# A change to a kernel

A Trainium2 kernel in raw Bass. Each change is traced through the code before it is run; then its result is given, and at the end why.

## The inputs

From the reference program:

~~~python
kernel_name = 'mk_flamingo_gated_d1_seqx_r4_48e99e'
~~~

The reference program's inputs, by name, type and shape:

~~~text
x: float32 [4, 1024, 256]
ctx_1024: float32 [4, 77, 256]
_lenS2: int32 [4]
g_xattn: float32 [1]
g_ffn: float32 [1]
L0_xattn_W: float32 [256, 256]
L0_xattn_b: float32 [256]
L0_ffn_router_w: float32 [8, 256]
L0_ffn_w_gate: float32 [8, 512, 256]
L0_ffn_w_up: float32 [8, 512, 256]
L0_ffn_w_down: float32 [8, 256, 512]
~~~

## The kernel

This version passes the check below. Parts that the changes do not touch are left out, as marked.

~~~python
import concourse.bass as bass
from concourse import mybir
from contextlib import ExitStack
F32 = mybir.dt.float32
F32R = mybir.dt.float32r
F16 = mybir.dt.float16
BF16 = mybir.dt.bfloat16
I32 = mybir.dt.int32
U32 = mybir.dt.uint32
ALU = mybir.AluOpType
ACT = mybir.ActivationFunctionType
AX = mybir.AxisListType
P = 128
BATCH, SEQ, D = 4, 1024, 256
CTX = 77
NE, HID, TOPK = 8, 512, 2
N = BATCH * SEQ
DC, HC = D // P, HID // P
G = 4
GROUPS = N // (G * P)
NT = N // P
QT = SEQ // P
KR = 96
RW = NE + 1
OW = D + RW
EPS = 1e-5
MASKED = -float(2 ** 100)
PT = 2 * P
PAIRS = (TOPK * N - NE) // PT + NE
LEAST = TOPK * N // PT
TILES = 2 * PAIRS
UNITS = TOPK * NT
CU = TOPK * G
CHUNK = 2 * CU
ROW = D + NE
CW = D
XR = 4
AHEAD = XR
DOWN = 2 * HID
HALVES, HW = DC, DOWN + HC // DC * D
PARTS = 4
PW = HALVES * HW // PARTS
HALF = HID // 2
DW = HC // DC * D
XS = 5
RANKS = G * NE
COUNTS, LIST = 2 * RANKS, P
def moe_flamingo(nc, x, xT, ctx_rows, ctxT, lens, g_x, g_f, w_rows, wT, b_row, b_col, router, weights, out):
    xn_rows = nc.dram_tensor("xn_rows", (N + P, ROW), F32, kind="Internal").ap()
    es = ExitStack()
    with es:
        def sb(name, shape, dt=F32, stack=es):
            return stack.enter_context(nc.sbuf_tensor(name, shape, dt))
        def pb(name, shape, stack):
            return stack.enter_context(nc.psum_tensor(name, shape, F32))
        def sem(name):
            return es.enter_context(nc.semaphore(name))
# ... lines 58 to 66 left out
        ex = sb("ex", [P, 2, G, CTX], F32, a)
        ctxT_sb = sb("ctxT_sb", [P, DC, BATCH * CTX], F32, a)
        wT_sb = sb("wT_sb", [P, DC, OW], F32, a)
        qrow = sb("qrow", [G, BATCH, SEQ // G], BF16, a)
        qpos = sb("qpos", [G, SEQ // G], F16, a)
        krow = sb("krow", [G, BATCH, G * KR], BF16, a)
        squares = sb("squares", [P, G, D], F32, a)
        squares2 = sb("squares2", [P, G, D], F32, a)
        brow = sb("brow", [CTX, D], F32, a)
        bias = sb("bias", [CTX, OW], F32, a)
        kr = sb("kr", [CTX + NE, BATCH, D], F32, a)
        w_sb = sb("w_sb", [P, DC, D], F32, a)
        vw = sb("vw", [CTX, BATCH, OW], F32, a)
        krT = sb("krT", [P, BATCH, DC, KR], F32, a)
        bcol = sb("bcol", [P, DC], F32, a)
        kst = sb("kst", [CTX + NE, BATCH, 6], F32, a)
        kmv = sb("kmv", [CTX + NE, BATCH, 2], F32, a)
        lens_i = sb("lens_i", [G, BATCH], I32, a)
        lens_f = sb("lens_f", [G, BATCH], F32, a)
        graw = sb("graw", [P, 2], F32, a)
        kpos = sb("kpos", [G, G, KR], F32, a)
        tri = sb("tri", [P, P], BF16, a)
        ones = sb("ones", [P, P], BF16, a)
# ... lines 90 to 96 left out
        ssq = sb("ssq", [P, 2, 2 * G], F32, a)
        mx = sb("mx", [P, 2, G], F32, a)
        ve = sb("ve", [P, 2, 2 * G], F32, a)
# ... lines 100 to 139 left out
        J = sb("J", [1, PAIRS], F32, a)
# ... lines 141 to 152 left out
        S = pb("S", [P, 2, 512], a)
        ET = pb("ET", [P, 512], a)
        L = pb("L", [P, 512], a)
        O = pb("O", [P, G // 2, 512], a)
        M = pb("M", [P, 512], a)
        W = pb("W", [P, 512], a)
# ... lines 159 to 166 left out
        XT = pb("XT", [P, DC, PT], es)
        GT = pb("GT", [P, 2, 512], es)
        UP = pb("UP", [P, 2, 512], es)
        Y = pb("Y", [P, 2, 512], es)
# ... lines 171 to 184 left out
        krT_copied = sem("krT_copied")
# ... lines 186 to 189 left out
        vw_copied = sem("vw_copied")
        gates_ready = sem("gates_ready")
        raw_loaded = sem("raw_loaded")
        dve_steps = sem("dve_steps")
        pool_steps = sem("pool_steps")
        scores_ready = sem("scores_ready")
        negmean_ready = sem("negmean_ready")
        ssq_ready = sem("ssq_ready")
        var_ready = sem("var_ready")
        ln_ready = sem("ln_ready")
        rsqrt_ready = sem("rsqrt_ready")
        negmax_ready = sem("negmax_ready")
# ... lines 202 to 205 left out
        rows_added = sem("rows_added")
# ... lines 207 to 244 left out
        x_loaded = [sem(f"x_loaded{i}") for i in range(3)]
# ... lines 246 to 251 left out
        KEYS, GATES, ROUTER, VALUES = 16 * 2, 16 * 2, 16 * 2, 16 * 2
        def slot_of(g):
            return g % XS * G
        def rows(g, t):
            return xg[:, slot_of(g) + t]
        def gate_up_of(e, q):
            return raw[:, bass.ds(e, 1), :].rearrange("p e (h n) -> p (e h) n", h=HALVES)[:, :, 0:DOWN].rearrange(
                "p h (w n) -> p h w n", w=2)[:, :, :, q * HALF:(q + 1) * HALF]
        def down_of(e):
            return raw[:, bass.ds(e, 1), :].rearrange("p e (h n) -> p (e h) n", h=HALVES)[:, :, DOWN:HW]
        def each_pair(eng, turn):
            with eng.Fori(0, LEAST // XR) as i:
                carried = None
                for s in range(XR):
                    carried = turn(XR * i + s, s, i, carried)
            used = eng.value_load(pairs_used[:], min_val=LEAST, max_val=PAIRS)
            def rest(j, carried):
                if j < PAIRS:
                    with eng.If(used > j):
                        rest(j + 1, turn(j, j % XR, j // XR, carried, PAIRS - 1 - j))
            rest(LEAST, None)
            return used
        block = es.enter_context(nc.Block())
        @block.sync
        def _(sp):
# ... lines 277 to 280 left out
            def load_x(g):
                sp.dma_start(xg[:, slot_of(g):slot_of(g) + G], x_v[:, g * G:(g + 1) * G, :]
                             ).then_inc(x_loaded[g % 3], 16)
            def load_xT(g):
                sp.dma_start(xTg[:, g % 2], xT_v[:, :, g * G * P:(g + 1) * G * P]).then_inc(xT_loaded[g % 2], 16)
            def load_weights(e, parts):
                if 0 < e < 4 and parts[0] == 0:
                    sp.wait_ge(raw_loaded, 16 * PARTS * e)
                for part in parts:
                    sp.dma_start(raw[:, e, part * PW:(part + 1) * PW],
                                 weights[e].rearrange("p h n -> p (h n)")[:, part * PW:(part + 1) * PW]
                                 ).then_inc(raw_loaded, 16)
            def store_xn(g):
                sp.wait_ge(rows_ready, g + 1)
                sp.dma_start(xn_v[:, g * G:(g + 1) * G, :], pay[:, g % 2]).then_inc(xn_stored[g % 2], 16)
# ... lines 296 to 306 left out
            load_x(1)
            sp.wait_ge(scores_ready, 1)
            load_xT(2)
            load_x(2)
            sp.wait_ge(scores_ready, 2)
            load_xT(3)
            sp.wait_ge(ssq_ready, 1)
            load_x(3)
            for g in range(4, 6):
                sp.wait_ge(scores_ready, g - 1)
                load_xT(g)
            for k in range(GROUPS):
                sp.wait_ge(rows_added, (k + 1) * G)
                sp.dma_start(out_v[:, k * G:(k + 1) * G, :], xg[:, slot_of(k):slot_of(k) + G]
                             ).then_inc(x2_stored[k % 2], 16)
                if k > 0:
                    store_xn(k - 1)
                if k + 4 < GROUPS:
                    if k > 0:
                        sp.wait_ge(x2_stored[(k - 1) % 2], 16 * ((k - 1) // 2 + 1))
                    sp.wait_ge(ssq_ready, k + 2)
                    load_x(k + 4)
                if k + 6 < GROUPS:
                    sp.wait_ge(scores_ready, k + 5)
                    load_xT(k + 6)
                if k >= GROUPS // 2:
                    e, part = divmod(PARTS // 2 * (k - GROUPS // 2), PARTS)
# ... lines 334 to 347 left out
            def rest(j):
                if j + AHEAD < PAIRS:
                    with sp.If(used > j):
                        sp.wait_ge(tile_loaded[(j + AHEAD) % XR], 32 * ((j + AHEAD) // XR + 1))
                        rest(j + 1)
# ... lines 353 to 356 left out
        def _(pool):
            gp = nc.gpsimd
            exact = dict(allow_small_or_imprecise_dtypes=True)
            gp.memset(ones[:], 1.0).then_inc(ones_ready, 1)
            gp.memset(ident[:], 1.0)
            gp.memset(kpos[:], -1.0).then_inc(pool_consts, 1)
# ... lines 363 to 392 left out
            def step(ins):
                done[0] += 1
                ins.then_inc(pool_steps, 1)
                pool.wait_ge(pool_steps, done[0])
            def normed_rows(k):
                q = k % 2
                pool.wait_ge(bias2_ready, k + 1)
                if k >= 2:
                    pool.wait_ge(xn_stored[q], 16 * (k // 2))
                for t in range(G):
                    gp.tensor_scalar(pay[:, q, t, 0:D], rows(k, t), rstd2[:, q, t:t + 1], nmr2[:, q, t:t + 1],
                                     ALU.mult, ALU.add)
            def routed(k):
                q = k % 2
                pool.wait_ge(chosen, k + 1)
                gp.tensor_tensor(picks[:, k], oh[:, k, 0], oh[:, k, 1], ALU.add).then_inc(picks_ready, 1)
                pool.wait_ge(gap_exp_ready, k + 1)
                gp.tensor_scalar(ed1[:], ed[:, q], 1.0, None, ALU.add).then_inc(gap_sum_ready, 1)
                if k == GROUPS - 1:
                    return
# ... lines 413 to 415 left out
                if k > 0:
                    pool.wait_ge(carry_ready, k)
                gp.tensor_tensor(carry[:, k + 1], carry[:, k], npicks[:], ALU.add).then_inc(carry_ready, 1)
            def weighed(k):
                q = k % 2
                both = [P, TOPK, G, NE]
                pool.wait_ge(share_ready, k + 1)
                step(gp.tensor_scalar(wk[:, 0], rw[:], gates[:, 1:2], None, ALU.mult))
                step(gp.tensor_tensor(wk[:, 1], wk[:, 0], ed[:, q], ALU.mult))
                step(gp.tensor_tensor(cw[:], oh[:, k], wk[:].unsqueeze(3).to_broadcast(both), ALU.mult))
                gp.tensor_tensor(pay[:, q, :, CW:ROW], cw[:, 0], cw[:, 1], ALU.add).then_inc(rows_ready, 1)
            for k in range(GROUPS):
                routed(k)
                normed_rows(k)
                weighed(k)
            def gather(j, t):
                s = j % XR
                if j >= XR:
                    pool.wait_ge(y_ready, 2 * (j - XR) + t + 1 + Y_READY0)
                gp.indirect_dma_start(out=xt[:, 2 * s + t, :], out_offset=None, in_=xn_rows,
                                      in_offset=bass.IndirectOffsetOnAxis(ap=idx[:, 2 * j + t:2 * j + t + 1], axis=0)
                                      ).then_inc(tile_loaded[s], 16)
            def add(j, t):
                pool.wait_ge(y_added, 16 * (2 * j + t) + Y_ADDED0)
                pool.wait_ge(y_ready, 2 * j + t + 1 + Y_READY0)
                gp.indirect_dma_start(
                    out=out, out_offset=bass.IndirectOffsetOnAxis(ap=idx[:, 2 * j + t:2 * j + t + 1], axis=0),
                    in_=y[:, j % 2, t, :], in_offset=None, compute_op=ALU.add).then_inc(y_added, 16)
            pool.wait_ge(idx_ready, 1)
            pool.wait_ge(pads_stored, 16)
# ... lines 446 to 457 left out
            def rest(j):
                if j < PAIRS:
                    with pool.If(used > j):
                        for t in range(2):
                            add(j, t)
                            if j + AHEAD < PAIRS:
                                gather(j + AHEAD, t)
                        rest(j + 1)
            rest(LEAST)
        @block.scalar
        def _(act):
            def load(dst, src, done):
                act.dma_start(dst, src).then_inc(done, 16)
            load(lens_i[:], lens.to_broadcast([G, BATCH]), lens_loaded)
            load(graw[:, 0:1], g_x.to_broadcast([P, 1]), gates_loaded)
# ... lines 473 to 476 left out
            load(ctxT_sb[:], ctxT.rearrange("(c p) k -> p c k", p=P), values_loaded)
            load(brow[:], b_row.to_broadcast([CTX, D]), bias_loaded)
            act.wait_ge(gates_loaded, GATES)
            nc.scalar.activation(gates[:], graw[:], ACT.Tanh).then_inc(gates_ready, 1)
            nc.scalar.preload_act_table_set("natural_log_exp_and_others")
            act.wait_ge(krT_ready, 1)
            nc.scalar.copy(krT[:, 0, :, 0:CTX + NE],
                           M[:, 0:DC * KR].rearrange("p (c k) -> p c k", c=DC)[:, :, 0:CTX + NE]).then_inc(krT_first, 1)
            def sum_squares(g, tiles):
                act.wait_ge(x_loaded[g % 3], 16 * (g // 3 + 1))
                act.wait_ge(negmean_ready, g + 1)
                for t in tiles:
                    last = nc.scalar.activation(squares[:, t], rows(g, t), ACT.Square, bias=negmean[:, g % 2, t:t + 1],
                                                accum_out=ssq[:, g % 2, t:t + 1])
                if t == G - 1:
                    last.then_inc(ssq_ready, 1)
            def sum_squares2(k):
                act.wait_ge(negmean2_ready, k + 1)
                for t in range(G):
                    act.wait_ge(rows_added, k * G + t + 1)
                    last = nc.scalar.activation(squares2[:, t], rows(k, t), ACT.Square, bias=negmean2[:, k % 2, t:t + 1],
                                                accum_out=ssq[:, k % 2, G + t:G + t + 1])
                last.then_inc(ssq2_ready, 1)
            def inverse_sqrt(n):
                act.wait_ge(var_ready, n + 1)
                nc.scalar.activation(lnv[:], ve[:, n % 2], ACT.Ln).then_inc(ln_ready, 1)
                act.wait_ge(ln_ready, n + 1)
                nc.scalar.activation(rt0[:], lnv[:], ACT.Exp, scale=-0.5).then_inc(rsqrt_ready, 1)
            def exponentials(g):
                q = g % 2
                act.wait_ge(negmax_ready, g + 1)
                for t in range(G):
                    last = nc.scalar.activation(ex[:, q, t], S[:, q, t * KR:t * KR + CTX], ACT.Exp,
                                                bias=nb[:, q, t:t + 1], scale=rt[:, q, t:t + 1],
                                                accum_out=rs[:, q, t:t + 1])
                last.then_inc(exp_ready, 1)
            def copy_expT(g):
                act.wait_ge(expT_ready, g + 1)
                nc.scalar.copy(eT[:], ET[0:CTX, :]).then_inc(expT_copied, 1)
            def exp_gap(k):
                act.wait_ge(gap_ready, k + 1)
                nc.scalar.activation(ed[:, k % 2], dl[:], ACT.Exp, scale=float(D) ** 0.5).then_inc(gap_exp_ready, 1)
            every, front, back = range(G), range(G // 2), range(G // 2, G)
            sum_squares(0, every)
            act.wait_ge(wr_ready, 1)
            nc.scalar.copy(wT_sb[:, :, D:OW], L[:, 0:DC * RW].rearrange("p (c k) -> p c k", c=DC)).then_inc(wr_copied, 1)
            inverse_sqrt(0)
            exponentials(0)
            sum_squares(1, front)
            copy_expT(0)
            sum_squares(1, back)
            inverse_sqrt(1)
            exponentials(1)
            copy_expT(1)
            for k in range(GROUPS):
                n = k + 2
                sum_squares2(k)
                if k == 0:
                    sum_squares(n, every)
                inverse_sqrt(n)
                if n + 1 < GROUPS:
                    sum_squares(n + 1, front)
                if n < GROUPS:
                    exponentials(n)
                exp_gap(k)
                if n + 1 < GROUPS:
                    sum_squares(n + 1, back)
                if n < GROUPS:
                    copy_expT(n)
            def weights_of(j):
                return act.value_load(pair_expert[0:1, bass.ds(j, 1)], min_val=0, max_val=NE - 1)
            def cut_gate_up(j, e, q):
                act.wait_ge(up_ready, 2 * j + q - 1)
                nc.scalar.copy(gu[:, 0, q], gate_up_of(e, q)).then_inc(gu_high[q], 1)
            def cut_down(j, e, b):
                act.wait_ge(down_ready, 2 * j - 2 + DOWN0)
                nc.scalar.copy(dn[:, 0, b], down_of(e)).then_inc(dn_high, 1)
            def tile_highs(j, b):
                act.wait_ge(xT_ready, j + 1)
                nc.scalar.copy(xtT[:, b, 0], XT[:]).then_inc(x_high, 1)
            def silu(j, q):
                act.wait_ge(gate_ready, 2 * j + q + 1)
                act.wait_ge(hid_low, 2 * j + q - 1 + LOW0)
                nc.scalar.activation(hid[:, q].rearrange("p h t -> p (h t)"), GT[:, q], ACT.Silu).then_inc(silu_ready, 1)
            def hid_highs(j, q):
                act.wait_ge(hid_ready, 2 * j + q + 1 + HID0)
                nc.scalar.copy(hT[:, 0, 2 * q:2 * q + 2], hid[:, q]).then_inc(hid_high, 1)
            def weigh(j, s, e):
                for t in range(2):
                    act.wait_ge(y_added, 32 * j + 16 * t - 48 + Y_ADDED0)
                    act.wait_ge(down_ready, 2 * j + t + 1 + DOWN0)
                    nc.scalar.mul(y[:, s % 2, t], Y[:, t, 0:D], xt[:, 2 * s + t, bass.ds(e + CW, 1)]).then_inc(y_ready, 1)
            nc.scalar.preload_act_table_set("silu_and_others")
            act.wait_ge(tables_ready, 1)
            e = act.value_load(pair_expert[0:1, 0:1], min_val=0, max_val=NE - 1)
            act.wait_ge(raw_loaded, 16 * PARTS * (e + 1))
            act.sem_inc(passed_act)
            for q in range(2):
# ... lines 575 to 578 left out
            silu(0, 0)
            def turn(j, s, i, known=None, behind=2):
                e, e1 = known or (weights_of(j), weights_of(j + 1) if behind > 0 else None)
                e2 = None
                if behind > 0:
                    act.wait_ge(raw_loaded, 16 * PARTS * (e1 + 1))
                    cut_gate_up(j + 1, e1, 0)
                hid_highs(j, 0)
# ... lines 587 to 600 left out
        def _(dve):
# ... lines 602 to 604 left out
            def per_expert(a):
                return a.unsqueeze(2).to_broadcast([P, G, NE])
            v.memset(ve[:], 1.0).then_inc(setup_steps, 1)
            dve.wait_ge(lens_loaded, 16)
            v.tensor_copy(lens_f[:], lens_i[:]).then_inc(setup_steps, 1)
            dve.wait_ge(setup_steps, 2)
            dve.wait_ge(mask_steps, 3)
            for b in range(BATCH):
                ts(krow[:, b], kpos[:].rearrange("p t k -> p (t k)"), lens_f[:, b:b + 1], MASKED, ALU.is_ge, ALU.mult)
                ts(qrow[:, b], qpos[:], lens_f[:, b:b + 1], None, ALU.is_ge).then_inc(masks_ready, 1)
            steps = [0]
            def mark(ins):
                steps[0] += 1
                ins.then_inc(dve_steps, 1)
                return steps[0]
            def after(step):
                dve.wait_ge(dve_steps, step)
# ... lines 622 to 625 left out
            for b in range(1, BATCH):
                measured = mark(v.bn_stats(kst[:, b], kr[:, b]))
            after(averaged)
            ts(kr[:, 0], kr[:, 0], kmv[:, 0, 0:1], None, ALU.subtract).then_inc(keys_centred, 1)
            after(measured)
            for b in range(1, BATCH):
                averaged = mark(v.bn_aggr(kmv[:, b], kst[:, b]))
            after(averaged)
            for b in range(1, BATCH):
                ts(kr[:, b], kr[:, b], kmv[:, b, 0:1], None, ALU.subtract).then_inc(keys_centred, 1)
            dve.wait_ge(pool_consts, 4)
            def by_tile(g):
                return S[:, g % 2, 0:G * KR].rearrange("p (t k) -> p t k", t=G)
            def negated_means(g):
                dve.wait_ge(scores_ready, g + 1)
                ts(negmean[:, g % 2], by_tile(g)[:, :, CTX + NE], -1.0 / D, None, ALU.mult).then_inc(negmean_ready, 1)
            def maxima(g):
                return mark(v.tensor_reduce(mx[:, g % 2], by_tile(g)[:, :, 0:CTX], axis=AX.X, op=ALU.max))
            def router_part(g):
                return mark(v.tensor_copy(sr[:, g % 2], by_tile(g)[:, :, CTX:CTX + RW]))
            def first_variances(g):
                dve.wait_ge(ssq_ready, g + 1)
                ts(ve[:, g % 2, 0:G], ssq[:, g % 2, 0:G], float(D) * EPS, None, ALU.add).then_inc(var_ready, 1)
            def refine(n):
                q = n % 2
                dve.wait_ge(rsqrt_ready, n + 1)
                after(mark(stt(out=rt0v[:], in0=rt0[:], scalar=-0.5, in1=ve[:, q], op0=ALU.mult, op1=ALU.mult)))
                after(mark(tt(out=rt0c[:], in0=rt0v[:], in1=rt0[:], op=ALU.mult)))
                after(mark(stt(out=rt[:, q], in0=rt0c[:], scalar=1.5, in1=rt0[:], op0=ALU.add, op1=ALU.mult)))
            def negated_maxima(g):
                q = g % 2
                stt(out=nb[:, q], in0=mx[:, q], scalar=-1.0, in1=rt[:, q, 0:G],
                    op0=ALU.mult, op1=ALU.mult).then_inc(negmax_ready, 1)
            def reciprocal_sums(g):
                dve.wait_ge(exp_ready, g + 1)
                return mark(v.reciprocal(rg[:, g % 2], rs[:, g % 2]))
            def share(k):
                dve.wait_ge(gap_sum_ready, k + 1)
                v.reciprocal(rw[:], ed1[:]).then_inc(share_ready, 1)
            def own_ranks(k):
                dve.wait_ge(ranks_ready, k + 1)
                at = k % 2 * RANKS
                ranks = L[:, at:at + RANKS].rearrange("p (t e) -> p t e", t=G)
                return mark(tt(out=po[:], in0=oh[:, k], in1=ranks.unsqueeze(1).to_broadcast(both), op=ALU.mult))
            def unit_ranks(k, own):
                after(own)
                with nc.allow_low_precision(reason="whole numbers below 2**24, summed in float32"):
                    return mark(v.tensor_reduce(rank[:, k * CU:(k + 1) * CU].rearrange("p (c t) -> p c t", c=TOPK),
                                                po[:], axis=AX.X, op=ALU.add))
            def low_bits(k, ranked):
                after(ranked)
                return mark(v.tensor_single_scalar(low_i[:], rank[:, k * CU:(k + 1) * CU], P - 1, ALU.bitwise_and))
            def low_places(k, masked):
                after(masked)
                v.tensor_copy(low[:, k * CU:(k + 1) * CU], low_i[:]).then_inc(places_ready, 1)
            def at_lows(k, units):
                if k < 0:
                    return
                dve.wait_ge(places_ready, k + 1)
                for u in units:
                    n = k * G + u % G
                    last = ts(at_low[:, k * CU + u], iota_p[:], low[:, k * CU + u:k * CU + u + 1], code[:, n:n + 1],
                              ALU.is_equal, ALU.mult)
                if u == CU - 1:
                    last.then_inc(low_ready, 1)
            def values(b):
                dve.wait_ge(vw_ready, b + 1)
                stt(out=vw[:, b], in0=W[0:CTX, 0:OW], scalar=gates[0:CTX, 0:1], in1=bias[:],
                    op0=ALU.mult, op1=ALU.add).then_inc(vw_copied, 1)
            negated_means(0)
            router_part(0)
            reduced = maxima(0)
            for b, bank in enumerate((ET, O[:, 0], O[:, 1]), 1):
                dve.wait_ge(krT_ready, b + 1)
                v.tensor_copy(krT[:, b, :, 0:CTX + NE],
                              bank[:, 0:DC * KR].rearrange("p (c k) -> p c k", c=DC)[:, :, 0:CTX + NE]).then_inc(krT_copied, 1)
            first_variances(0)
            dve.wait_ge(gates_ready, 1)
            dve.wait_ge(bias_loaded, 16)
            ts(bias[:, 0:D], brow[:], gates[0:CTX, 0:1], None, ALU.mult)
            refine(0)
            after(reduced)
            negated_maxima(0)
            negated_means(1)
            router_part(1)
            reduced = maxima(1)
            dve.wait_ge(bias_ready, 1)
            after(mark(ts(bias[:, D:OW], M[0:CTX, 0:RW], gates[0:CTX, 0:1], None, ALU.mult)))
            values(0)
            inverted = reciprocal_sums(0)
            first_variances(1)
            values(1)
            refine(1)
            after(reduced)
            negated_maxima(1)
            for k in range(GROUPS):
                q, n = k % 2, k + 2
                more = n < GROUPS
                dve.wait_ge(attn_ready, k + 1)
                after(inverted)
                def add_rows(t):
                    return stt(out=rows(k, t), in0=O[:, t // 2, t % 2 * D:(t % 2 + 1) * D], scalar=rg[:, q, t:t + 1],
                               in1=rows(k, t), op0=ALU.mult, op1=ALU.add)
                scaled = mark(tt(out=lg0[:], in0=M[:, 0:G * RW].rearrange("p (t e) -> p t e", t=G),
                                 in1=rg[:, q].unsqueeze(2).to_broadcast([P, G, RW]), op=ALU.mult))
                add_rows(0).then_inc(rows_added, 1)
                after(scaled)
                summed = mark(tt(out=lg1[:], in0=lg0[:], in1=sr[:, q], op=ALU.add))
                add_rows(1).then_inc(rows_added, 1)
                after(summed)
                ts(negmean2[:, q], lg1[:, :, NE], -1.0 / D, None, ALU.mult).then_inc(negmean2_ready, 1)
                add_rows(2).then_inc(rows_added, 1)
                add_rows(3).then_inc(rows_added, 1)
                behind = -1 if k == GROUPS - 1 else k - 2
                at_lows(behind, range(0, 2))
                if k == 0:
                    negated_means(n)
                    reciprocal_sums(1)
                else:
                    share(k - 1)
                if n + 1 < GROUPS:
                    negated_means(n + 1)
                if more:
                    reduced = maxima(n)
                    router_part(n)
                if k > 0:
                    own = own_ranks(k - 1)
                    at_lows(behind, range(2, 3))
                    ranked = unit_ranks(k - 1, own)
                    at_lows(behind, range(3, 4))
                    masked = low_bits(k - 1, ranked)
                    at_lows(behind, range(4, 5))
                    low_places(k - 1, masked)
                dve.wait_ge(ssq2_ready, k + 1)
                if more:
                    dve.wait_ge(ssq_ready, n + 1)
                    ts(ve[:, q], ssq[:, q], float(D) * EPS, None, ALU.add).then_inc(var_ready, 1)
                else:
                    ts(ve[:, q, G:2 * G], ssq[:, q, G:2 * G], float(D) * EPS, None, ALU.add).then_inc(var_ready, 1)
                at_lows(behind, range(5, 8))
                if k < 2:
                    values(k + 2)
                refine(n)
                if more:
                    after(reduced)
                    negated_maxima(n)
                logits = mark(tt(out=lg[:], in0=lg1[:, :, 0:NE], in1=per_expert(rt[:, q, G:2 * G]), op=ALU.mult))
                root = mark(ts(rstd2[:, q], rt[:, q, G:2 * G], float(D) ** 0.5, None, ALU.mult))
                after(logits)
                for t in range(G):
                    last = v.max(m8[:, t], lg[:, t])
                largest = mark(last)
                after(root)
                tt(out=nmr2[:, q], in0=negmean2[:, q], in1=rstd2[:, q], op=ALU.mult).then_inc(bias2_ready, 1)
                after(largest)
                tt(out=dl[:], in0=m8[:, :, 1], in1=m8[:, :, 0], op=ALU.subtract).then_inc(gap_ready, 1)
                for t in range(G):
                    last = v.max_index(mi[:, t], m8[:, t], lg[:, t])
                after(mark(last))
                tt(out=oh[:, k], in0=iota_e[:].unsqueeze(1).unsqueeze(1).to_broadcast(both),
                   in1=mi[:, :, 0:TOPK].rearrange("p t e -> p e t").unsqueeze(3).to_broadcast(both),
                   op=ALU.is_equal).then_inc(chosen, 1)
                if more:
                    inverted = reciprocal_sums(n)
                else:
                    at_lows(k - 1, range(CU))
            last_group = GROUPS - 1
            share(last_group)
            dve.wait_ge(chosen, GROUPS)
            ranked = unit_ranks(last_group, own_ranks(last_group))
            masked = low_bits(last_group, ranked)
            high_bits = mark(v.tensor_single_scalar(high[:], rank[:], P.bit_length() - 1, ALU.logical_shift_right))
            low_places(last_group, masked)
            dve.wait_ge(counts_ready, 1)
            counted = mark(ts(nti[:], L[:, COUNTS:COUNTS + NE], float(PT - 1), None, ALU.add))
            at_lows(last_group, range(0, 1))
            after(counted)
# ... lines 803 to 838 left out
            after(shifted)
            stt(out=idx[:], in0=size[:], scalar=-1.0, in1=shift[:], op0=ALU.add, op1=ALU.add).then_inc(idx_ready, 1)
            after(mark(tt(out=past[:], in0=J[:].unsqueeze(2).to_broadcast([1, PAIRS, NE]),
                          in1=cum[0:1, :].unsqueeze(1).to_broadcast([1, PAIRS, NE]), op=ALU.is_ge)))
            after(mark(v.tensor_reduce(tex[:], past[:], axis=AX.X, op=ALU.add)))
            ts(pairs_used[:], cum[0:1, NE - 1:NE], 0.5, None, ALU.mult)
            ts(pair_expert[:], tex[:], float(NE - 1), None, ALU.min).then_inc(tables_ready, 1)
            dve.wait_ge(tables_ready, 1)
            def low_of(out, whole, high):
                return tt(out=out, in0=whole, in1=high.bitcast(F32), op=ALU.subtract)
            def weights_of(j):
                return dve.value_load(pair_expert[0:1, bass.ds(j, 1)], min_val=0, max_val=NE - 1)
            def cut_gate_up(j, e, q):
                dve.wait_ge(gu_high[q], j + 1)
                low_of(gu[:, 1, q], gate_up_of(e, q), gu[:, 0, q]).then_inc(gu_low[q], 1)
            def cut_down(j, e, b):
                dve.wait_ge(dn_high, j + 1)
                low_of(dn[:, 1, b], down_of(e), dn[:, 0, b]).then_inc(dn_low, 1)
            def tile_lows(j, b):
                dve.wait_ge(x_high, j + 1)
                low_of(xtT[:, b, 1], XT[:], xtT[:, b, 0]).then_inc(x_low, 1)
            def gate_up(j, q):
                dve.wait_ge(silu_ready, 2 * j + q + 1 + SILU0)
                dve.wait_ge(up_ready, 2 * j + q + 1)
                wide = hid[:, q].rearrange("p h t -> p (h t)")
                tt(out=wide, in0=wide, in1=UP[:, q], op=ALU.mult).then_inc(hid_ready, 1)
            def hid_lows(j, q):
                dve.wait_ge(hid_high, 2 * j + q + 1)
                low_of(hT[:, 1, 2 * q:2 * q + 2], hid[:, q], hT[:, 0, 2 * q:2 * q + 2]).then_inc(hid_low, 1)
# ... lines 868 to 872 left out
            cut_down(0, e, 0)
            def turn(j, s, i, e=None, behind=2):
                gate_up(j, 0)
                if behind > 0:
# ... lines 877 to 882 left out
                hid_lows(j, 1)
                if behind > 0:
                    cut_gate_up(j + 1, e1, 1)
                    cut_down(j + 1, e1, (s + 1) % 2)
            each_pair(dve, turn)
        @block.tensor
        def _(pe):
            mm = nc.tensor.matmul
            def keep_busy(count):
                for _ in range(count):
                    mm(W[:], ones[:], ones[:].unsqueeze(1).to_broadcast([P, G, P]), start=True, stop=True)
            pe.wait_ge(ones_ready, 1)
            keep_busy(20)
            pe.wait_ge(pool_consts, 2)
            def transpose_keys(b, bank):
                pe.wait_ge(keys_centred, b + 1)
                for c in range(DC):
                    last = nc.tensor.transpose(bank[:, c * KR:c * KR + CTX + NE], kr[:, b, c * P:(c + 1) * P],
                                               ident[0:CTX + NE, 0:CTX + NE])
                last.then_inc(krT_ready, 1)
            def scores(g):
                q, b = g % 2, g * G // QT
                pe.wait_ge(masks_ready, b + 1)
                pe.wait_ge(xT_loaded[q], 16 * (g // 2 + 1))
                if b > 0:
                    pe.wait_ge(krT_copied, b)
                if g >= 2:
                    pe.wait_ge(exp_ready, g - 1)
                at = g * G * P % SEQ // G
                mm(S[:, q, 0:G * KR], qrow[:, b, at:at + P], krow[:, b], start=True, stop=True)
                for t in range(G):
                    for c in range(DC):
                        last = mm(S[:, q, t * KR:(t + 1) * KR], xTg[:, q, c, t * P:(t + 1) * P], krT[:, b, c, :],
                                  start=False, stop=(c == DC - 1), skip_group_check=True)
                last.then_inc(scores_ready, 1)
            keep_busy(4)
            transpose_keys(0, M)
            keep_busy(3)
            pe.wait_ge(pool_consts, 3)
            pe.wait_ge(krT_first, 1)
            scores(0)
            for b, bank in enumerate((ET, O[:, 0], O[:, 1]), 1):
                transpose_keys(b, bank)
            pe.wait_ge(router_loaded, ROUTER)
            routerT = krT[:, 0, :, CTX:CTX + RW]
            for dc in range(DC):
                for c in range(DC):
                    last = mm(L[:, dc * RW:(dc + 1) * RW], w_sb[:, c, dc * P:(dc + 1) * P], routerT[:, c],
                              start=(c == 0), stop=(c == DC - 1))
            last.then_inc(wr_ready, 1)
            keep_busy(4)
            scores(1)
            for c in range(DC):
                last = mm(M[0:CTX, 0:RW], bcol[:, c:c + 1].to_broadcast([P, CTX]), routerT[:, c], start=(c == 0), stop=(c == DC - 1))
            last.then_inc(bias_ready, 1)
            pe.wait_ge(values_loaded, VALUES)
            pe.wait_ge(wr_copied, 1)
            def values(b):
                if b > 0:
                    pe.wait_ge(vw_copied, b)
                for c in range(DC):
                    last = mm(W[0:CTX, 0:OW], ctxT_sb[:, c, b * CTX:(b + 1) * CTX], wT_sb[:, c], start=(c == 0), stop=(c == DC - 1))
                last.then_inc(vw_ready, 1)
            values(0)
            pe.wait_ge(krT_copied, BATCH - 1)
            def transpose_exp(g):
                pe.wait_ge(exp_ready, g + 1)
                for t in range(G):
                    last = nc.tensor.transpose(ET[0:CTX, t * P:(t + 1) * P], ex[:, g % 2, t], ident[:])
                last.then_inc(expT_ready, 1)
            def attention(g):
                b = g * G // QT
                pe.wait_ge(expT_copied, g + 1)
                for t in range(G):
                    keys = eT[:, t * P:(t + 1) * P]
                    mm(M[:, t * RW:(t + 1) * RW], keys, vw[:, b, D:OW], start=True, stop=True)
                    last = mm(O[:, t // 2, t % 2 * D:(t % 2 + 1) * D], keys, vw[:, b, 0:D], start=True, stop=True)
                last.then_inc(attn_ready, 1)
            def ranks(k):
                pe.wait_ge(picks_ready, k + 1)
                at = k % 2 * RANKS
                to = L[:, at:at + RANKS].rearrange("p (t e) -> p t e", t=G)
                mm(to, ones[:], carry[:, k].unsqueeze(1).to_broadcast([P, G, NE]), start=True, stop=False)
                for t in range(G - 1):
                    mm(to[:, t + 1:G], ones[:], picks[:, k, t:t + 1].to_broadcast([P, G - 1 - t, NE]),
                       start=False, stop=False, skip_group_check=True)
                mm(to, tri[:], picks[:, k], start=False, stop=True).then_inc(ranks_ready, 1)
            transpose_exp(0)
            values(1)
            attention(0)
            scores(2)
            transpose_exp(1)
            scores(3)
            for k in range(GROUPS):
                if k > 0:
                    ranks(k - 1)
                if k + 1 < GROUPS:
                    pe.wait_ge(rows_added, (k + 1) * G)
                    attention(k + 1)
                if k < 2:
                    values(k + 2)
                elif k + 2 < GROUPS:
                    pe.wait_ge(vw_copied, BATCH)
                    keep_busy(3)
                if k + 2 < GROUPS:
                    transpose_exp(k + 2)
                if k + 4 < GROUPS:
                    scores(k + 4)
                if 2 <= k < GROUPS - 2:
                    keep_busy(2)
            pe.wait_ge(picks_ready, GROUPS)
            counts = L[:, COUNTS:COUNTS + NE]
            mm(counts, ones[:], carry[:, GROUPS - 1], start=True, stop=False)
            for t in range(G):
                last = mm(counts, ones[:], picks[:, GROUPS - 1, t], start=False, stop=(t == G - 1))
            last.then_inc(counts_ready, 1)
            ranks(GROUPS - 1)
            for u in range(UNITS):
                if u % CHUNK == 0:
                    pe.wait_ge(tile_hot, u // CHUNK + 1)
                if u % CU == 0:
                    pe.wait_ge(low_ready, u // CU + 1)
                last = mm(L[:, LIST:LIST + TILES], at_low[:, u], at_tile[:, u], start=(u == 0), stop=(u == UNITS - 1))
            last.then_inc(list_ready, 1)
            keep_busy(22)
            def transpose_pair(j, s, i):
                pe.wait_ge(tile_loaded[s], 32 * (i + 1))
                pe.wait_ge(x_low, j)
                for t in range(2):
                    for c in range(DC):
                        last = nc.tensor.transpose(XT[:, c, t * P:(t + 1) * P], xt[:, 2 * s + t, c * P:(c + 1) * P], ident[:])
                last.then_inc(xT_ready, 1)
            HI_LO = ((0, 0), (0, 1), (1, 0))
            def first_layer(bank, b, q, w):
                for h in range(2):
                    for c in range(DC):
                        for n, (px, pw) in enumerate(HI_LO):
                            last = mm(bank[:, h * PT:(h + 1) * PT], gu[:, pw, q, c, w, h * P:(h + 1) * P], xtT[:, b, px, c],
                                      start=(c == 0 and n == 0), stop=(c == DC - 1 and n == 2))
                return last
            def gate(j, b, q):
                pe.wait_ge(gu_low[q], j + 1)
                pe.wait_ge(silu_ready, 2 * j + q - 1 + SILU0)
                first_layer(GT[:, q], b, q, 0).then_inc(gate_ready, 1)
            def up(j, b, q):
                pe.wait_ge(hid_ready, 2 * j + q - 1 + HID0)
                first_layer(UP[:, q], b, q, 1).then_inc(up_ready, 1)
# ... lines 1030 to 1051 left out
            transpose_pair(1, 1, 0)
            def turn(j, s, i, none=None, behind=2):
                b = s % 2
                gate(j, b, 1)
                up(j, b, 1)
                if behind > 1:
                    transpose_pair(j + 2, (s + 2) % XR, i + (s + 2) // XR)
                if behind > 0:
                    pe.wait_ge(x_low, j + 2)
                    gate(j + 1, 1 - b, 0)
                down(j, b)
                if behind > 0:
                    up(j + 1, 1 - b, 0)
            each_pair(pe, turn)
def kernel(x, ctx_1024, _lenS2, g_xattn, g_ffn, L0_xattn_W, L0_xattn_b, L0_ffn_router_w, L0_ffn_w_gate,
# ... lines 1067 to 1070 left out
    rows = np.asarray(x).reshape(N, D)
    ctx = np.asarray(ctx_1024)
    W = np.asarray(L0_xattn_W)
    b = np.asarray(L0_xattn_b)
    def by_chunk(w):
        e, rows_, cols = w.shape
        return w.reshape(e, rows_ // P, P, cols).transpose(0, 2, 1, 3)
# ... lines 1078 to 1090 left out
    for name, a in laid_out.items():
        a = np.ascontiguousarray(a)
        arrays[f"in_{name}"] = a
        args.append(nc.dram_tensor(f"in_{name}", a.shape, mybir.dt.from_np(a.dtype), kind="ExternalInput").ap())
    args.append(nc.dram_tensor("out_rows", (N + P, D), F32, kind="ExternalOutput").ap())
# ... lines 1096 to 1099 left out
~~~

## The check

Each version is built for the chip and then run in the instruction-level simulator with its race detector on. The run must end, and the outputs must be finite and agree with the reference within bounds. A version can fail by a data race, a semaphore race, a deadlock, NaN or inf, wrong values, a read of memory that it has not written, or a refusal by the build. The simulator fills memory that was never written with NaN and refuses most reads of bytes that still belong to an earlier tile.

## Change 1, to the kernel above

~~~diff
--- before.py
+++ after.py
@@ -75,6 +75,8 @@
         brow = sb("brow", [CTX, D], F32, a)
         bias = sb("bias", [CTX, OW], F32, a)
         kr = sb("kr", [CTX + NE, BATCH, D], F32, a)
+        xst = sb("xst", [P, G, 6], F32, a)
+        xmv = sb("xmv", [P, G, 2], F32, a)
         w_sb = sb("w_sb", [P, DC, D], F32, a)
         vw = sb("vw", [CTX, BATCH, OW], F32, a)
         krT = sb("krT", [P, BATCH, DC, KR], F32, a)
@@ -310,7 +312,7 @@
             load_x(2)
             sp.wait_ge(scores_ready, 2)
             load_xT(3)
-            sp.wait_ge(ssq_ready, 1)
+            sp.wait_ge(var_ready, 1)
             load_x(3)
             for g in range(4, 6):
                 sp.wait_ge(scores_ready, g - 1)
@@ -324,7 +326,7 @@
                 if k + 4 < GROUPS:
                     if k > 0:
                         sp.wait_ge(x2_stored[(k - 1) % 2], 16 * ((k - 1) // 2 + 1))
-                    sp.wait_ge(ssq_ready, k + 2)
+                    sp.wait_ge(ssq_ready, k + 1)
                     load_x(k + 4)
                 if k + 6 < GROUPS:
                     sp.wait_ge(scores_ready, k + 5)
@@ -482,13 +484,15 @@
             act.wait_ge(krT_ready, 1)
             nc.scalar.copy(krT[:, 0, :, 0:CTX + NE],
                            M[:, 0:DC * KR].rearrange("p (c k) -> p c k", c=DC)[:, :, 0:CTX + NE]).then_inc(krT_first, 1)
+            def tiles_of(g):
+                return range(G // 2 if g == 2 else G)
             def sum_squares(g, tiles):
                 act.wait_ge(x_loaded[g % 3], 16 * (g // 3 + 1))
-                act.wait_ge(negmean_ready, g + 1)
+                act.wait_ge(negmean_ready, g)
                 for t in tiles:
                     last = nc.scalar.activation(squares[:, t], rows(g, t), ACT.Square, bias=negmean[:, g % 2, t:t + 1],
                                                 accum_out=ssq[:, g % 2, t:t + 1])
-                if t == G - 1:
+                if t == tiles_of(g)[-1]:
                     last.then_inc(ssq_ready, 1)
             def sum_squares2(k):
                 act.wait_ge(negmean2_ready, k + 1)
@@ -516,23 +520,22 @@
             def exp_gap(k):
                 act.wait_ge(gap_ready, k + 1)
                 nc.scalar.activation(ed[:, k % 2], dl[:], ACT.Exp, scale=float(D) ** 0.5).then_inc(gap_exp_ready, 1)
-            every, front, back = range(G), range(G // 2), range(G // 2, G)
-            sum_squares(0, every)
+            front, back = range(G // 2), range(G // 2, G)
+            inverse_sqrt(0)
             act.wait_ge(wr_ready, 1)
             nc.scalar.copy(wT_sb[:, :, D:OW], L[:, 0:DC * RW].rearrange("p (c k) -> p c k", c=DC)).then_inc(wr_copied, 1)
-            inverse_sqrt(0)
             exponentials(0)
             sum_squares(1, front)
             copy_expT(0)
             sum_squares(1, back)
             inverse_sqrt(1)
             exponentials(1)
-            copy_expT(1)
             for k in range(GROUPS):
                 n = k + 2
                 sum_squares2(k)
                 if k == 0:
-                    sum_squares(n, every)
+                    copy_expT(1)
+                    sum_squares(n, tiles_of(n))
                 inverse_sqrt(n)
                 if n + 1 < GROUPS:
                     sum_squares(n + 1, front)
@@ -633,6 +636,14 @@
             after(averaged)
             for b in range(1, BATCH):
                 ts(kr[:, b], kr[:, b], kmv[:, b, 0:1], None, ALU.subtract).then_inc(keys_centred, 1)
+            dve.wait_ge(x_loaded[0], 16)
+            for t in range(G):
+                measured = mark(v.bn_stats(xst[:, t], rows(0, t)))
+            after(measured)
+            for t in range(G):
+                averaged = mark(v.bn_aggr(xmv[:, t], xst[:, t]))
+            after(averaged)
+            ts(ve[:, 0, 0:G], xmv[:, :, 1], float(D), float(D) * EPS, ALU.mult, ALU.add).then_inc(var_ready, 1)
             dve.wait_ge(pool_consts, 4)
             def by_tile(g):
                 return S[:, g % 2, 0:G * KR].rearrange("p (t k) -> p t k", t=G)
@@ -644,7 +655,7 @@
             def router_part(g):
                 return mark(v.tensor_copy(sr[:, g % 2], by_tile(g)[:, :, CTX:CTX + RW]))
             def first_variances(g):
-                dve.wait_ge(ssq_ready, g + 1)
+                dve.wait_ge(ssq_ready, g)
                 ts(ve[:, g % 2, 0:G], ssq[:, g % 2, 0:G], float(D) * EPS, None, ALU.add).then_inc(var_ready, 1)
             def refine(n):
                 q = n % 2
@@ -692,20 +703,19 @@
                 dve.wait_ge(vw_ready, b + 1)
                 stt(out=vw[:, b], in0=W[0:CTX, 0:OW], scalar=gates[0:CTX, 0:1], in1=bias[:],
                     op0=ALU.mult, op1=ALU.add).then_inc(vw_copied, 1)
-            negated_means(0)
+            dve.wait_ge(scores_ready, 1)
+            reduced = maxima(0)
             router_part(0)
-            reduced = maxima(0)
+            refine(0)
+            after(reduced)
+            negated_maxima(0)
             for b, bank in enumerate((ET, O[:, 0], O[:, 1]), 1):
                 dve.wait_ge(krT_ready, b + 1)
                 v.tensor_copy(krT[:, b, :, 0:CTX + NE],
                               bank[:, 0:DC * KR].rearrange("p (c k) -> p c k", c=DC)[:, :, 0:CTX + NE]).then_inc(krT_copied, 1)
-            first_variances(0)
             dve.wait_ge(gates_ready, 1)
             dve.wait_ge(bias_loaded, 16)
             ts(bias[:, 0:D], brow[:], gates[0:CTX, 0:1], None, ALU.mult)
-            refine(0)
-            after(reduced)
-            negated_maxima(0)
             negated_means(1)
             router_part(1)
             reduced = maxima(1)
@@ -714,7 +724,6 @@
             values(0)
             inverted = reciprocal_sums(0)
             first_variances(1)
-            values(1)
             refine(1)
             after(reduced)
             negated_maxima(1)
@@ -736,11 +745,21 @@
                 ts(negmean2[:, q], lg1[:, :, NE], -1.0 / D, None, ALU.mult).then_inc(negmean2_ready, 1)
                 add_rows(2).then_inc(rows_added, 1)
                 add_rows(3).then_inc(rows_added, 1)
-                behind = -1 if k == GROUPS - 1 else k - 2
+                behind = k - 2
                 at_lows(behind, range(0, 2))
                 if k == 0:
+                    dve.wait_ge(x_loaded[n], 16)
+                    for t in range(G // 2, G):
+                        measured = mark(v.bn_stats(xst[:, t], rows(n, t)))
                     negated_means(n)
+                    after(measured)
+                    for t in range(G // 2, G):
+                        averaged = mark(v.bn_aggr(xmv[:, t], xst[:, t]))
                     reciprocal_sums(1)
+                    after(averaged)
+                    squared = mark(ts(ssq[:, 0, G // 2:G], xmv[:, G // 2:G, 1], float(D), None, ALU.mult))
+                    values(1)
+                    after(squared)
                 else:
                     share(k - 1)
                 if n + 1 < GROUPS:
@@ -758,13 +777,11 @@
                     low_places(k - 1, masked)
                 dve.wait_ge(ssq2_ready, k + 1)
                 if more:
-                    dve.wait_ge(ssq_ready, n + 1)
+                    dve.wait_ge(ssq_ready, n)
                     ts(ve[:, q], ssq[:, q], float(D) * EPS, None, ALU.add).then_inc(var_ready, 1)
                 else:
                     ts(ve[:, q, G:2 * G], ssq[:, q, G:2 * G], float(D) * EPS, None, ALU.add).then_inc(var_ready, 1)
                 at_lows(behind, range(5, 8))
-                if k < 2:
-                    values(k + 2)
                 refine(n)
                 if more:
                     after(reduced)
@@ -787,8 +804,10 @@
                    op=ALU.is_equal).then_inc(chosen, 1)
                 if more:
                     inverted = reciprocal_sums(n)
-                else:
+                elif k == GROUPS - 1:
                     at_lows(k - 1, range(CU))
+                if k < 2:
+                    values(k + 2)
             last_group = GROUPS - 1
             share(last_group)
             dve.wait_ge(chosen, GROUPS)
@@ -888,11 +907,11 @@
         @block.tensor
         def _(pe):
             mm = nc.tensor.matmul
-            def keep_busy(count):
+            def keep_busy(count, bank):
                 for _ in range(count):
-                    mm(W[:], ones[:], ones[:].unsqueeze(1).to_broadcast([P, G, P]), start=True, stop=True)
+                    mm(bank[:], ones[:], ones[:].unsqueeze(1).to_broadcast([P, G, P]), start=True, stop=True)
             pe.wait_ge(ones_ready, 1)
-            keep_busy(20)
+            keep_busy(20, W)
             pe.wait_ge(pool_consts, 2)
             def transpose_keys(b, bank):
                 pe.wait_ge(keys_centred, b + 1)
@@ -915,9 +934,9 @@
                         last = mm(S[:, q, t * KR:(t + 1) * KR], xTg[:, q, c, t * P:(t + 1) * P], krT[:, b, c, :],
                                   start=False, stop=(c == DC - 1), skip_group_check=True)
                 last.then_inc(scores_ready, 1)
-            keep_busy(4)
+            keep_busy(4, W)
             transpose_keys(0, M)
-            keep_busy(3)
+            keep_busy(3, W)
             pe.wait_ge(pool_consts, 3)
             pe.wait_ge(krT_first, 1)
             scores(0)
@@ -930,7 +949,6 @@
                     last = mm(L[:, dc * RW:(dc + 1) * RW], w_sb[:, c, dc * P:(dc + 1) * P], routerT[:, c],
                               start=(c == 0), stop=(c == DC - 1))
             last.then_inc(wr_ready, 1)
-            keep_busy(4)
             scores(1)
             for c in range(DC):
                 last = mm(M[0:CTX, 0:RW], bcol[:, c:c + 1].to_broadcast([P, CTX]), routerT[:, c], start=(c == 0), stop=(c == DC - 1))
@@ -943,8 +961,6 @@
                 for c in range(DC):
                     last = mm(W[0:CTX, 0:OW], ctxT_sb[:, c, b * CTX:(b + 1) * CTX], wT_sb[:, c], start=(c == 0), stop=(c == DC - 1))
                 last.then_inc(vw_ready, 1)
-            values(0)
-            pe.wait_ge(krT_copied, BATCH - 1)
             def transpose_exp(g):
                 pe.wait_ge(exp_ready, g + 1)
                 for t in range(G):
@@ -952,6 +968,7 @@
                 last.then_inc(expT_ready, 1)
             def attention(g):
                 b = g * G // QT
+                pe.wait_ge(vw_copied, b + 1)
                 pe.wait_ge(expT_copied, g + 1)
                 for t in range(G):
                     keys = eT[:, t * P:(t + 1) * P]
@@ -967,29 +984,30 @@
                     mm(to[:, t + 1:G], ones[:], picks[:, k, t:t + 1].to_broadcast([P, G - 1 - t, NE]),
                        start=False, stop=False, skip_group_check=True)
                 mm(to, tri[:], picks[:, k], start=False, stop=True).then_inc(ranks_ready, 1)
+            pe.wait_ge(krT_copied, BATCH - 1)
             transpose_exp(0)
-            values(1)
+            values(0)
             attention(0)
             scores(2)
             transpose_exp(1)
             scores(3)
-            for k in range(GROUPS):
-                if k > 0:
-                    ranks(k - 1)
-                if k + 1 < GROUPS:
-                    pe.wait_ge(rows_added, (k + 1) * G)
-                    attention(k + 1)
+            values(1)
+            for k in range(GROUPS - 1):
+                pe.wait_ge(rows_added, (k + 1) * G)
+                attention(k + 1)
                 if k < 2:
                     values(k + 2)
-                elif k + 2 < GROUPS:
-                    pe.wait_ge(vw_copied, BATCH)
-                    keep_busy(3)
+                keep_busy(10 if k == 0 else 5, ET)
                 if k + 2 < GROUPS:
                     transpose_exp(k + 2)
                 if k + 4 < GROUPS:
                     scores(k + 4)
-                if 2 <= k < GROUPS - 2:
-                    keep_busy(2)
+                else:
+                    keep_busy(9, W)
+                ranks(k)
+                if k >= 2:
+                    keep_busy(4, W)
+            keep_busy(22, W)
             pe.wait_ge(picks_ready, GROUPS)
             counts = L[:, COUNTS:COUNTS + NE]
             mm(counts, ones[:], carry[:, GROUPS - 1], start=True, stop=False)
@@ -997,6 +1015,7 @@
                 last = mm(counts, ones[:], picks[:, GROUPS - 1, t], start=False, stop=(t == G - 1))
             last.then_inc(counts_ready, 1)
             ranks(GROUPS - 1)
+            keep_busy(18, W)
             for u in range(UNITS):
                 if u % CHUNK == 0:
                     pe.wait_ge(tile_hot, u // CHUNK + 1)
@@ -1004,7 +1023,7 @@
                     pe.wait_ge(low_ready, u // CU + 1)
                 last = mm(L[:, LIST:LIST + TILES], at_low[:, u], at_tile[:, u], start=(u == 0), stop=(u == UNITS - 1))
             last.then_inc(list_ready, 1)
-            keep_busy(22)
+            keep_busy(22, W)
             def transpose_pair(j, s, i):
                 pe.wait_ge(tile_loaded[s], 32 * (i + 1))
                 pe.wait_ge(x_low, j)
~~~

### Trace

1. Hunks in order.
- SBUF: `xst` [P,4,6] and `xmv` [P,4,2], F32, 96 + 32 bytes per partition.
- SP: `load_x(3)` now waits `var_ready` 1; `load_x(k + 4)` waits `ssq_ready` k+1.
- ACT: `tiles_of`; `sum_squares` waits `negmean_ready` g; group 0 dropped; group 2 keeps tiles 0–1; `copy_expT(1)` moves into k=0 after `sum_squares2(0)`.
- DVE: `bn_stats`/`bn_aggr` for group 0 (into `ve`) and group 2 tiles 2–3 (into `ssq`); waits on `ssq_ready` fall by one; `negated_means(0)` and `first_variances(0)` go; `refine(0)` moves before the krT copies; `values(1..3)` move later; `behind` changes.
- PE: `keep_busy` takes a bank (W or ET); `attention` waits `vw_copied` b+1; `values`, `ranks` and the loop bounds move.

2. `ssq_ready`. Group g now gives count g. `sum_squares(1, front)` ends at t=1 while `tiles_of(1)[-1]` is 3, so only `back` increments. Group 2 runs range(2), and t=1 matches. Groups 3..7 finish in `back`, for a total of 7. The largest waits are 7 in DVE (n=7) and 4 in SP (k=3). `negmean_ready` also shifts: `negated_means(1)` gives 1, (2) gives 2. Counts and waits agree.

3. Can an `x_loaded` increment from a later load satisfy an unfinished wait? `x_loaded[0]`: DVE waits 16 and then produces `var_ready` 1, which SP needs for `load_x(3)`; ACT waits 32 for group 3 and produces `ssq_ready` 3, needed at k=2 for `load_x(6)`. `x_loaded[1]`: group 1 gives `ssq_ready` 1 before `load_x(4)`; group 4 gives 4 before `load_x(7)`. `x_loaded[2]` has two waiters, ACT and the new DVE wait in k=0. `load_x(5)` needs `ssq_ready` 2 for ACT, and `sp.wait_ge(rows_added, 8)`, which DVE produces only in k=1, after its own wait. No mixing.

4. New statistics. `rows(0, t)` is [P,256] after a direct wait; outputs are [P,6] and [P,2], the forms `kst` and `kmv` already use. `after(measured)` and `after(averaged)` separate the dependent steps. `xmv[:, :, 1]` times 256 plus 256·EPS equals the former squared sum about the mean plus 256·EPS. `ve` was memset, with `setup_steps` waited, so columns 4:8 are 1.0 when ACT takes Ln. `var_ready` order remains group 0, group 1, then the loop.

5. Group 2's `ssq[:, 0]`. ACT writes columns 0:2 (`sum_squares(2)`) and 4:8 (`sum_squares2(0)`); DVE writes 2:4 with `after(squared)`. The read of all eight follows waits on `ssq2_ready` 1 and `ssq_ready` 2. Does ACT's `sum_squares(4)` overwrite them too early? It follows `inverse_sqrt(3)`, which waits `var_ready` 4, later than that read. Reuse of `xst` and `xmv` in k=0 comes after `refine(0)` waited on `rsqrt_ready` 1, hence after the `ve` write.

6. Startup order. DVE: `var_ready` 1, `scores_ready` 1, `maxima(0)`, `router_part(0)`, then `refine(0)` waiting `rsqrt_ready` 1. ACT's `inverse_sqrt(0)` needs only `var_ready` 1 after the first krT copy, whose PE transpose needs `keys_centred` 1, already given. ACT then waits `wr_ready`; PE reaches it after `scores(0)` and key transposes. `exponentials(0)` needs `negmax_ready` 1. Is `router_part(0)` finished before `scores(2)` rewrites S bank 0? Its mark precedes those of `refine(0)`, and each `after(mark(...))` there needs every earlier mark, so `negmax_ready`, then `exp_ready`, cover it. The dispatch of `load_x(0)` lies in left-out lines.

7. PE before the loop: `krT_copied` 3, `transpose_exp(0)`, `values(0)`, `attention(0)`. DVE waits `vw_ready` 1 after `bias_ready`; PE gets there with `exp_ready` 1 and three krT copies, all earlier on DVE. `attention(0)` waits `vw_copied` 1; that also follows DVE's read of M, because `after(mark(ts(bias[:, D:OW], M...` precedes `values(0)`. Then `scores(2)`, `transpose_exp(1)` (ET freed by `expT_copied` 1), `scores(3)`, `values(1)` with W freed by `vw_copied` 1. All need only DVE work before its loop.

8. Trip k=0. DVE takes `attn_ready` 1, emits `rows_added` 4, waits `x_loaded[2]`, `scores_ready` 3, `exp_ready` 2, `vw_ready` 2: all are reachable from step 7. ACT's `copy_expT(1)` waits behind `sum_squares2(0)`, which needs `negmean2_ready` 1 and `rows_added` 4, both available. PE's `attention(1)` then gets `expT_copied` 2; `values(2)` gets `vw_copied` 2 from DVE's `values(1)`. `transpose_exp(2)` needs `exp_ready` 3: DVE reaches `var_ready` 3 with `ssq_ready` 2, and ACT answers. `scores(4)`, then `ranks(0)` needs `picks_ready` 1, from `chosen` 1 on DVE. DVE's closing `values(2)` waits `vw_ready` 3, queued on PE before all this. No cycle.

9. `ranks(k)` formerly opened trip k+1; now it closes trip k, the same place between `scores(k + 4)` and the next `rows_added` wait. L: `picks_ready` k+1 implies `chosen` k+1, issued after DVE read L in `own_ranks(k - 1)` and passed `after(own)`. Trip 6 ends with `ranks(6)`; `ranks(7)` follows the counts as before.

10. `keep_busy(…, ET)`. Could ACT still be reading ET? `attention(k + 1)` waits `expT_copied` k+2 first, the newest copy at that point; the next copy waits for `expT_ready` from a later transpose. Clean in k=0, 3 and 6.

11. `keep_busy(4, W)` at k=2, with the old `vw_copied` BATCH wait gone. Does PE write W while DVE reads it in `values(3)`? `attention(3)` asks only `vw_copied` 2, so that wait does not protect it. However, PE also waited `rows_added` 12 in trip 2; DVE issues those in its trip 2, after `values(3)` at the end of trip 1. The Trainium skill describes the Vector queue as strict FIFO, with the next op held until the pipe drains; the kernel's batch increments (`last.then_inc(low_ready, 1)`) also rest on in-order DVE completion. The read is therefore over. Trip 1's `values(3)` waits `vw_copied` 3, from the end of DVE trip 0: reachable. Reads of `vw[:, b]` are covered: `attention(6)` waits 4.

12. `at_lows`. Before: k=6 did groups 4 and 5, k=7 group 6. Now k=6 does 4, k=7 does 5 through `behind`, then 6. `places_ready` 6 exists from trip 6, and 7 from `low_places(6)` in trip 7. `low_ready` still rises in group order.

13. Tail. `keep_busy(22, W)` and `keep_busy(18, W)` touch W, whose readers are done. By allocation order the es tensors take seven banks, and W is the eighth of stack `a`. 128 more bytes of SBUF is small; the total cannot be formed.

14. Operands: `bank[:]` is [P,512] for both W and ET, one bank each, with a [P,4,128] moving view. bn inputs are SBUF. No illegal form appears.

15. Weighing: no fault follows from the printed lines. The riskiest access is the W write at k=2, closed by `pe.wait_ge(rows_added, (k + 1) * G)` together with DVE order; the second is DVE's `x_loaded[2]` wait, closed by `rows_added` 8 in SP. The forecast is that the version passes.

Verdict before the run: it passes the check (chance of passing: 84 in 100).

### Result

The version passed the check. It also gave the right result on a Trainium2 chip.

## Why change 1 passed

A near version failed with a data race:

~~~text
PsumBankConflict: PSUM bank conflict (core 0): Activation READ(S) and the earlier DVE READ(S) both use PSUM bank 0, partitions 0-31, and nothing orders them: the earlier instruction is DVE instruction #37 and engine Activation is only synchronized with DVE instructions through #36.
Prior Instruction I-2413 : DVE TensorCopy out=[dt.float32@sr_set:[[72, 128], [1, 36]]] in=[dt.float32@S_set+77:[[1024, 128], [96, 4], [1, 9]]]  update:S[dve_steps]++1
[cut]
~~~

From that version to this one:

~~~diff
--- before.py
+++ after.py
@@ -706,8 +706,8 @@
             dve.wait_ge(scores_ready, 1)
             reduced = maxima(0)
+            router_part(0)
             refine(0)
             after(reduced)
             negated_maxima(0)
-            router_part(0)
             for b, bank in enumerate((ET, O[:, 0], O[:, 1]), 1):
                 dve.wait_ge(krT_ready, b + 1)
@@ -985,7 +985,7 @@
                        start=False, stop=False, skip_group_check=True)
                 mm(to, tri[:], picks[:, k], start=False, stop=True).then_inc(ranks_ready, 1)
+            pe.wait_ge(krT_copied, BATCH - 1)
             transpose_exp(0)
             values(0)
-            pe.wait_ge(krT_copied, BATCH - 1)
             attention(0)
             scores(2)
~~~

The place most easily broken is PSUM bank 0 of `S` at startup. The change drops `negated_means(0)` and moves `refine(0)` and `negated_maxima(0)` ahead of the krT copies. ACT's `exponentials(0)` reads `S[:, 0]` once `negmax_ready` has reached 1, and DVE's `router_part(0)` reads the same bank.

In this version `router_part(0)` comes before `refine(0)`. Its `mark` is counted in `dve_steps` before the marks of `refine(0)`, so each `after(mark(...))` there waits for a count that includes the copy. `negated_maxima(0)`, which increments `negmax_ready`, follows those waits, so the copy is finished before ACT reads.

The near version had `router_part(0)` after `negated_maxima(0)`. The message names that pair: the DVE TensorCopy into `sr` from `S` at offset 77 (`CTX`), and an ACT read of `S`, with ACT synchronized only through the DVE instruction just before the copy. Both accesses are reads. The rule is in the message and in the Trainium skill's PSUM page: two engines on one bank and quadrant collide, reads against reads included.

The second hunk puts `pe.wait_ge(krT_copied, BATCH - 1)` before `transpose_exp(0)`, which writes ET, the bank that the first DVE krT copy reads. With `router_part(0)` and `negmax_ready` both ahead of those copies, `exp_ready` does not cover that read. The near version lacked the wait there too, but its message names only the `S` pair, so what its absence alone would give is not shown.

The trace in hindsight. The forecast was right. Step 6 decided it: it found that `router_part(0)`'s mark is covered by the `after` waits in `refine(0)`, though it asked about PE's `scores(2)` rewriting the bank and not ACT's read, the pair the message names; the same line closes both.

Step 7 lists `krT_copied` 3 before `transpose_exp(0)` but does not say that it guards ET.

Step 5 stands: the read of `ssq[:, 0]` in trip 0 gives `var_ready` 3, and `inverse_sqrt(3)` waits for 4; group 3's squares in between write `ssq[:, 1]`.

Step 13's "the es tensors take seven banks" is true as a count: XT takes one bank and GT, UP and Y two each, seven in all. Their placement rests on left-out lines. The pass settles the W reuse doubt of step 11 for the simulator.

To carry over. When an increment that releases another engine onto a PSUM bank is moved earlier, check that every read of that bank on the releasing engine is complete before it or waits until the other engine's access is finished, since two engines reading one bank and quadrant with nothing ordering them also collide.
